# Start-up load order, staging plan and small-table semaphores of the fused four-layer kernel

A Trainium2 kernel in raw Bass, reviewed for correctness before it was run.

## The reference

~~~python
import numpy as np
import jax
import jax.numpy as jnp
def _softmax(x, axis=-1):
    return jax.nn.softmax(x, axis=axis)
def _gelu(x):
    return jax.nn.gelu(x, approximate=True)
def _silu(x):
    return jax.nn.silu(x)
def _sigmoid(x):
    return jax.nn.sigmoid(x)
def _layernorm(x, axis=-1, eps=1e-05):
    m = jnp.mean(x, axis=axis, keepdims=True)
    v = jnp.var(x, axis=axis, keepdims=True)
    return (x - m) / jnp.sqrt(v + eps)
def _scatter_add(tgt, idx, src, axis=0):
    return tgt.at[idx].add(src)
def _segment_sum(src, seg, n):
    return jax.ops.segment_sum(src, seg, n)
kernel_name = 'mk_cond_resid_d4_seqx_r2_c711b4'
def setup_inputs(seed: int=0):
    np.random.seed(seed)
    _w = jnp.asarray
    def _rec_inputs():
        import jax
        import jax.numpy as jnp
        _rk = jax.random.key(seed)
        x = -0.0003929 + 0.9999 * jax.random.normal(jax.random.fold_in(_rk, 1), (2, 2048, 512), jnp.float32)
        _lenS = 2048 - jax.random.randint(jax.random.fold_in(_rk, 7), (2,), 0, max(1, 2048 // 4) + 1, jnp.int32)
        _lenS2 = 2048 - jax.random.randint(jax.random.fold_in(_rk, 8), (2,), 0, max(1, 2048 // 4) + 1, jnp.int32)
        itok_B_0_63 = jax.random.randint(jax.random.fold_in(_rk, 11), (2,), 0, 64, jnp.int32)
        itok_B_0_7 = jax.random.randint(jax.random.fold_in(_rk, 12), (2,), 0, 8, jnp.int32)
        itok_B_0_8 = jax.random.randint(jax.random.fold_in(_rk, 13), (2,), 0, 9, jnp.int32)
        itok_B_0_3 = jax.random.randint(jax.random.fold_in(_rk, 14), (2,), 0, 4, jnp.int32)
        return (x, itok_B_0_63, itok_B_0_7, itok_B_0_8, itok_B_0_3)
    x, itok_B_0_63, itok_B_0_7, itok_B_0_8, itok_B_0_3 = _rec_inputs()
    def _L0_cond_setup():
        import jax, jax.numpy as jnp
        import numpy as np
        NUM_CATEGORIES = 64
        INPUT_DIM = 512
        HIDDEN_DIM = 512
        B = 128
        S = 64
        key = jax.random.key(seed)
        kx, kc, kw = jax.random.split(key, 3)
        x = jax.random.normal(kx, (B, S, INPUT_DIM), dtype=jnp.float32)
        cat_ids = jax.random.randint(kc, (B,), 0, NUM_CATEGORIES, dtype=jnp.int32)
        W = 0.02 * jax.random.normal(kw, (NUM_CATEGORIES, INPUT_DIM, HIDDEN_DIM), dtype=jnp.float32)
        b = jnp.zeros((NUM_CATEGORIES, HIDDEN_DIM), dtype=jnp.float32)
        return {'x': x, 'cat_ids': cat_ids, 'W': W, 'b': b}
    _L0_cond_all = _L0_cond_setup()
    _L0_cond_in = {k: v for k, v in _L0_cond_all.items() if k in ('W', 'b')}
    del _L0_cond_all
    def _L1_cond_setup():
        import jax, jax.numpy as jnp
        import numpy as np
        B, S, D, F = (32, 256, 512, 2048)
        R_COMMON, R_DOMAIN, E = (16, 16, 8)
        ALPHA = 2.0
        def _expert_lora(x, expert_ids, Wa, Wb):
            Ab = Wa[expert_ids]
            Bb = Wb[expert_ids]
            low = jnp.einsum('bsd,brd->bsr', x, Ab)
            return ALPHA * jnp.einsum('bsr,bor->bso', low, Bb)
        key = jax.random.key(seed)
        ks = jax.random.split(key, 12)
        sd = lambda k, shape: jax.random.normal(k, shape, dtype=jnp.float32) * (1.0 / np.sqrt(shape[-1]))
        return {'hidden_states': jax.random.normal(ks[0], (B, S, D), dtype=jnp.float32), 'expert_ids': jax.random.randint(ks[1], (B,), 0, E, dtype=jnp.int32), 'wi': sd(ks[2], (F, D)), 'wo': sd(ks[3], (D, F)), 'common_wi_a': sd(ks[4], (R_COMMON, D)), 'common_wi_b': sd(ks[5], (F, R_COMMON)), 'common_wo_a': sd(ks[6], (R_COMMON, F)), 'common_wo_b': sd(ks[7], (D, R_COMMON)), 'experts_wi_a': sd(ks[8], (E, R_DOMAIN, D)), 'experts_wi_b': sd(ks[9], (F, R_DOMAIN)) * jnp.ones((E, 1, 1)) * 0.0 + sd(ks[9], (E, F, R_DOMAIN)), 'experts_wo_a': sd(ks[10], (E, R_DOMAIN, F)), 'experts_wo_b': sd(ks[11], (E, D, R_DOMAIN))}
    _L1_cond_all = _L1_cond_setup()
    _L1_cond_in = {k: v for k, v in _L1_cond_all.items() if k in ('wi', 'wo', 'common_wi_a', 'common_wi_b', 'common_wo_a', 'common_wo_b', 'experts_wi_a', 'experts_wi_b', 'experts_wo_a', 'experts_wo_b')}
    del _L1_cond_all
    def _L2_cond_setup():
        import jax, jax.numpy as jnp
        import numpy as np
        LN_EPS = 1e-05
        key = jax.random.key(seed)
        ks = jax.random.split(key, 8)
        B, S, H, A, L = (32, 1024, 512, 128, 10)
        return {'hidden_states': jax.random.normal(ks[0], (B, S, H), dtype=jnp.float32), 'language_ids': jax.random.randint(ks[1], (B,), 0, L, dtype=jnp.int64), 'W1': jax.random.normal(ks[2], (L, H, A), dtype=jnp.float32) * (1.0 / np.sqrt(H)), 'b1': jnp.zeros((L, A), dtype=jnp.float32), 'W2': jax.random.normal(ks[3], (L, A, H), dtype=jnp.float32) * (1.0 / np.sqrt(A)), 'b2': jnp.zeros((L, H), dtype=jnp.float32), 'gamma': jnp.ones((L, H), dtype=jnp.float32), 'beta': jnp.zeros((L, H), dtype=jnp.float32)}
    _L2_cond_all = _L2_cond_setup()
    _L2_cond_in = {k: v for k, v in _L2_cond_all.items() if k in ('W1', 'b1', 'W2', 'b2', 'gamma', 'beta')}
    del _L2_cond_all
    def _L3_cond_setup():
        import jax, jax.numpy as jnp
        import numpy as np
        D = 512
        RANK = 16
        ALPHA = 16.0
        SCALING = ALPHA / RANK
        N_LANG = 4
        B, S = (32, 1024)
        key = jax.random.key(seed)
        k1, k2, k3, k4, k5 = jax.random.split(key, 5)
        x = jax.random.normal(k1, (B, S, D), dtype=jnp.float32)
        language_ids = jax.random.randint(k2, (B,), 0, N_LANG, dtype=jnp.int32)
        lora_A = jax.random.normal(k3, (N_LANG, RANK, D), dtype=jnp.float32) * 0.02
        lora_B = jax.random.normal(k4, (N_LANG, D, RANK), dtype=jnp.float32) * 0.02
        lang_embed = jax.random.normal(k5, (N_LANG, D), dtype=jnp.float32) * 0.02
        return {'x': x, 'language_ids': language_ids, 'lora_A': lora_A, 'lora_B': lora_B, 'lang_embed': lang_embed}
    _L3_cond_all = _L3_cond_setup()
    _L3_cond_in = {k: v for k, v in _L3_cond_all.items() if k in ('lora_A', 'lora_B', 'lang_embed')}
    del _L3_cond_all
    return {'x': x, 'itok_B_0_63': itok_B_0_63, 'itok_B_0_7': itok_B_0_7, 'itok_B_0_8': itok_B_0_8, 'itok_B_0_3': itok_B_0_3, 'L0_cond_W': _L0_cond_in['W'], 'L0_cond_b': _L0_cond_in['b'], 'L1_cond_wi': _L1_cond_in['wi'], 'L1_cond_wo': _L1_cond_in['wo'], 'L1_cond_common_wi_a': _L1_cond_in['common_wi_a'], 'L1_cond_common_wi_b': _L1_cond_in['common_wi_b'], 'L1_cond_common_wo_a': _L1_cond_in['common_wo_a'], 'L1_cond_common_wo_b': _L1_cond_in['common_wo_b'], 'L1_cond_experts_wi_a': _L1_cond_in['experts_wi_a'], 'L1_cond_experts_wi_b': _L1_cond_in['experts_wi_b'], 'L1_cond_experts_wo_a': _L1_cond_in['experts_wo_a'], 'L1_cond_experts_wo_b': _L1_cond_in['experts_wo_b'], 'L2_cond_W1': _L2_cond_in['W1'], 'L2_cond_b1': _L2_cond_in['b1'], 'L2_cond_W2': _L2_cond_in['W2'], 'L2_cond_b2': _L2_cond_in['b2'], 'L2_cond_gamma': _L2_cond_in['gamma'], 'L2_cond_beta': _L2_cond_in['beta'], 'L3_cond_lora_A': _L3_cond_in['lora_A'], 'L3_cond_lora_B': _L3_cond_in['lora_B'], 'L3_cond_lang_embed': _L3_cond_in['lang_embed']}
def reference(x, itok_B_0_63, itok_B_0_7, itok_B_0_8, itok_B_0_3, L0_cond_W, L0_cond_b, L1_cond_wi, L1_cond_wo, L1_cond_common_wi_a, L1_cond_common_wi_b, L1_cond_common_wo_a, L1_cond_common_wo_b, L1_cond_experts_wi_a, L1_cond_experts_wi_b, L1_cond_experts_wo_a, L1_cond_experts_wo_b, L2_cond_W1, L2_cond_b1, L2_cond_W2, L2_cond_b2, L2_cond_gamma, L2_cond_beta, L3_cond_lora_A, L3_cond_lora_B, L3_cond_lang_embed):
    import jax
    import jax.numpy as jnp
    def _L0_cond_ref(x, cat_ids, W, b):
        import jax, jax.numpy as jnp
        import numpy as np
        NUM_CATEGORIES = 64
        INPUT_DIM = 512
        HIDDEN_DIM = 512
        B = 128
        S = 64
        selected_W = W[cat_ids]
        selected_b = b[cat_ids]
        out = jnp.einsum('bsd,bdh->bsh', x, selected_W) + selected_b[:, None, :]
        return out
    def _L1_cond_ref(hidden_states, expert_ids, wi, wo, common_wi_a, common_wi_b, common_wo_a, common_wo_b, experts_wi_a, experts_wi_b, experts_wo_a, experts_wo_b):
        import jax, jax.numpy as jnp
        import numpy as np
        B, S, D, F = (32, 256, 512, 2048)
        R_COMMON, R_DOMAIN, E = (16, 16, 8)
        ALPHA = 2.0
        def _expert_lora(x, expert_ids, Wa, Wb):
            Ab = Wa[expert_ids]
            Bb = Wb[expert_ids]
            low = jnp.einsum('bsd,brd->bsr', x, Ab)
            return ALPHA * jnp.einsum('bsr,bor->bso', low, Bb)
        x = hidden_states
        hidden_i = jnp.einsum('bsd,fd->bsf', x, wi)
        hidden_i += ALPHA * jnp.einsum('bsr,fr->bsf', jnp.einsum('bsd,rd->bsr', x, common_wi_a), common_wi_b)
        hidden_i += _expert_lora(x, expert_ids, experts_wi_a, experts_wi_b)
        hidden_i = jax.nn.relu(hidden_i)
        hidden_o = jnp.einsum('bsf,df->bsd', hidden_i, wo)
        hidden_o += ALPHA * jnp.einsum('bsr,dr->bsd', jnp.einsum('bsf,rf->bsr', hidden_i, common_wo_a), common_wo_b)
        hidden_o += _expert_lora(hidden_i, expert_ids, experts_wo_a, experts_wo_b)
        return hidden_o
    def _L2_cond_ref(hidden_states, language_ids, W1, b1, W2, b2, gamma, beta):
        import jax, jax.numpy as jnp
        import numpy as np
        LN_EPS = 1e-05
        w1 = W1[language_ids]
        w2 = W2[language_ids]
        h = jnp.einsum('bsh,bha->bsa', hidden_states, w1) + b1[language_ids][:, None, :]
        h = jax.nn.relu(h)
        adapted = jnp.einsum('bsa,bah->bsh', h, w2) + b2[language_ids][:, None, :]
        x = hidden_states + adapted
        mean = jnp.mean(x, axis=-1, keepdims=True)
        var = jnp.mean(jnp.square(x - mean), axis=-1, keepdims=True)
        normed = (x - mean) * jax.lax.rsqrt(var + LN_EPS)
        return normed * gamma[language_ids][:, None, :] + beta[language_ids][:, None, :]
    def _L3_cond_ref(x, language_ids, lora_A, lora_B, lang_embed):
        import jax, jax.numpy as jnp
        import numpy as np
        D = 512
        RANK = 16
        ALPHA = 16.0
        SCALING = ALPHA / RANK
        N_LANG = 4
        B, S = (32, 1024)
        A = lora_A[language_ids]
        Bm = lora_B[language_ids]
        emb = lang_embed[language_ids]
        t = jnp.einsum('bsd,brd->bsr', x, A)
        lora_out = jnp.einsum('bsr,bdr->bsd', t, Bm) * SCALING
        return lora_out + emb[:, None, :]
    x = x + _L0_cond_ref(x, itok_B_0_63, L0_cond_W, L0_cond_b)
    x = x + _L1_cond_ref(x, itok_B_0_7, L1_cond_wi, L1_cond_wo, L1_cond_common_wi_a, L1_cond_common_wi_b, L1_cond_common_wo_a, L1_cond_common_wo_b, L1_cond_experts_wi_a, L1_cond_experts_wi_b, L1_cond_experts_wo_a, L1_cond_experts_wo_b)
    x = x + _L2_cond_ref(x, itok_B_0_8, L2_cond_W1, L2_cond_b1, L2_cond_W2, L2_cond_b2, L2_cond_gamma, L2_cond_beta)
    x = x + _L3_cond_ref(x, itok_B_0_3, L3_cond_lora_A, L3_cond_lora_B, L3_cond_lang_embed)
    return x
_drawn_inputs = setup_inputs
def setup_inputs(seed=0):
    import zlib
    import numpy as np
    out = dict(_drawn_inputs(seed))
    spreads = {'L0_cond_b': (0.0, 0.1),
     'L2_cond_b1': (0.0, 2.0),
     'L2_cond_b2': (0.0, 2.0),
     'L2_cond_gamma': (1.0, 0.6),
     'L2_cond_beta': (0.0, 0.629)}
    factors = {'L3_cond_lang_embed': 23.443}
    for name, (base, spread) in spreads.items():
        noise = np.random.default_rng([zlib.crc32(name.encode()), seed]).standard_normal(out[name].shape)
        drawn = base * np.exp(spread * noise) if base else spread * noise
        out[name] = jnp.asarray(drawn.astype(out[name].dtype))
    for name, factor in factors.items():
        out[name] = (out[name] * factor).astype(out[name].dtype)
    return out
~~~

## The kernel before

This version passed the check below.

Parts that the change does not touch are left out, as marked.

~~~python
from contextlib import ExitStack
import concourse.bass as bass
from concourse import mybir
F32 = mybir.dt.float32
F16 = mybir.dt.float16
I32 = mybir.dt.int32
ALU = mybir.AluOpType
ACT = mybir.ActivationFunctionType
P = 128
D = 512
F = 2048
NB = 2
T = 512
GROUPS = 8
PASSES = GROUPS + 1
HALF = T // 2
QUARTER = T // 4
PER_SEQ = GROUPS // NB
DC = D // P
FC = F // P
RANK = 16
R2 = 2 * RANK
R6 = 3 * R2
W0_SCALE = 64.0
HIDDEN_SCALE = 16.0
WO_SCALE = 64.0
LORA_ALPHA = 2.0
WI_B_SCALE = 4.0
WI_A_SCALE = LORA_ALPHA * HIDDEN_SCALE / WI_B_SCALE
WO_B_SCALE = 4.0
WO_A_SCALE = LORA_ALPHA * WO_SCALE / WO_B_SCALE
W1_SCALE = 32.0
W2_SCALE = 16.0
A3_SCALE = 64.0
B3_SCALE = 64.0
LN_EPS = 1e-5
STAGE_SLOTS = 6
HIDDEN_SLOTS = 3
SUM_SLOTS = 2
WARM_UPS = 20
B2_AT, GAMMA_AT, BETA_AT, B1_AT, VEC2 = 0, DC, 2 * DC, 3 * DC, 3 * DC + 1
def staging_plan():
    plan = {(0, -1): [("W0", 0, k) for k in range(DC)]
            + [("WiA", 0, 0), ("WiB", 0, 0), ("WoB", 0, 0), ("WoA", 0, 0)]
            + [("w", 0, u) for u in range(4)]}
    later = [("W1", 0, 0), ("W2", 0, 0), ("B3", 0, 0)] + [("W0", 1, k) for k in range(DC)]
    later += [("WiA", 1, 0), ("WoB", 1, 0)] + [(n, 1, j) for j in range(4) for n in ("WiB", "WoA")]
    later += [("W1", 1, 0), ("W2", 1, 0), ("B3", 1, 0)]
    for k in range(FC):
        plan[0, k] = [("w", 0, 2 * k + 4), ("w", 0, 2 * k + 5)] if k < FC - 2 else []
        if k in (1, 5, 9):
            plan[0, k] += [("WiB", 0, k // 4 + 1), ("WoA", 0, k // 4 + 1)]
        elif k > 1:
            plan[0, k] += later[:2]
            later = later[2:]
    assert not later
    plan[PER_SEQ, -1] = [("w", 1, u) for u in range(4)]
    for k in range(FC - 2):
        plan[PER_SEQ, k] = [("w", 1, 2 * k + 4), ("w", 1, 2 * k + 5)]
    return plan
def build(nc, x, ids, w0, b0, wi, wo, wi_a, wi_b, wo_a, wo_b, w1, w2, vec2, a3, b3, emb, out):
    plan = staging_plan()
    order = [item for place in plan.values() for item in place]
    at = {item: n for n, item in enumerate(order)}
    plain = [item for item in order if item[0] != "w"]
    plain_at = {item: n for n, item in enumerate(plain)}
    ctx = ExitStack()
    with ctx:
        def sb(name, shape, dt=F32):
            return ctx.enter_context(nc.sbuf_tensor(name, shape, dt))
        def sem(name):
            return ctx.enter_context(nc.semaphore(name))
        wi_h, wi_l = (sb(f"wi_{p}", [P, FC, DC, P], F16) for p in "hl")
        wo_h, wo_l = (sb(f"wo_{p}", [P, FC, D], F16) for p in "hl")
        w0_h, w0_l = (sb(f"w0_{p}", [P, NB, DC, D], F16) for p in "hl")
        w1_h, w1_l = (sb(f"w1_{p}", [P, NB, DC, P], F16) for p in "hl")
        w2_h, w2_l = (sb(f"w2_{p}", [P, NB, D], F16) for p in "hl")
        wi_a_s = sb("wi_a_s", [R6, NB, D], F16)
        wi_b_s = sb("wi_b_s", [R6, NB, F], F16)
        wo_a_s = sb("wo_a_s", [R6, NB, F], F16)
        wo_b_s = sb("wo_b_s", [R6, NB, D], F16)
        a3_s = sb("a3_s", [P, NB, DC, R2], F16)
        b3_s = sb("b3_s", [R6, NB, D], F16)
        stage = sb("stage", [P, STAGE_SLOTS, D])
        wsum = sb("wsum", [P, SUM_SLOTS, D])
        x_in = sb("x_in", [P, DC, T])
        x_h, x_l = (sb(f"x_{p}", [P, DC, T], F16) for p in "hl")
        x1 = sb("x1", [P, DC, T])
        x1_h, x1_l = (sb(f"x1_{p}", [P, DC, T], F16) for p in "hl")
        hid_h, hid_l = (sb(f"hid_{p}", [P, HIDDEN_SLOTS, T], F16) for p in "hl")
        x2 = sb("x2", [P, DC, T])
        x23_h, x23_l = (sb(f"x23_{p}", [P, DC, T], F16) for p in "hl")
        y = sb("y", [P, DC, T])
        o = sb("o", [P, DC, T])
        up_h, up_l = (sb(f"up_{p}", [P, T], F16) for p in "hl")
        total = sb("total", [P, T])
        up = total
        total_h, total_l = (sb(f"total_{p}", [P, T], F16) for p in "hl")
        rstd = sb("rstd", [P, T])
        low_s = sb("low_s", [R6, T], F16)
        b0_s = sb("b0_s", [P, NB, DC])
        vec2_s = sb("vec2_s", [P, NB, VEC2])
        emb_s = sb("emb_s", [P, NB, DC])
        a3_in = sb("a3_in", [P, NB, DC, RANK])
        ids_s = sb("ids_s", [1, 4 * NB], I32)
        ident = sb("ident", [P, P])
        ones = sb("ones", [P, P], F16)
        eps = sb("eps", [P, 1])
        acc = [ctx.enter_context(nc.psum_tensor(f"acc{m}", [P, T], F32)) for m in range(DC)]
        hid = [ctx.enter_context(nc.psum_tensor(f"hid{m}", [P, T], F32)) for m in range(2)]
        side = ctx.enter_context(nc.psum_tensor("side", [P, T], F32))
        merge = ctx.enter_context(nc.psum_tensor("merge", [P, T], F32))
        l0_bank = [hid[0], hid[1], hid[0], hid[1]]
        whole = (slice(0, T), side, [side])
        half = (slice(0, HALF), side, [side])
        parts = [(slice(0, QUARTER), hid[0], [acc[0], acc[1], side]),
                 (slice(QUARTER, HALF), hid[1], [acc[2], acc[3], merge])]
        def merge_bank(b, u):
            return side if b == 0 and u % 2 else merge
        small_in = sem("small_in")
        x0_in = [sem(f"x0_in{c}") for c in range(DC)]
        x_loaded = sem("x_loaded")
        stage_in = [sem(f"stage_in{n}") for n in range(STAGE_SLOTS)]
        stored = sem("stored")
        l0_done = sem("l0_done")
        hid_done = sem("hid_done")
        chunk_done = sem("chunk_done")
        acc_done = sem("acc_done")
        up_done = sem("up_done")
        down_done = sem("down_done")
        stat_done = [sem(f"stat_done{n}") for n in range(2)]
        low_done = sem("low_done")
        lora_done = sem("lora_done")
        merge_done = sem("merge_done")
        x_high = sem("x_high")
        x1_full = sem("x1_full")
        hid_high = sem("hid_high")
        x2_high = sem("x2_high")
        up_full = sem("up_full")
        adapted = sem("adapted")
        total_high = [sem(f"total_high{n}") for n in range(2)]
        squared = sem("squared")
        std_done = sem("std_done")
        scaled = sem("scaled")
        x3_high = sem("x3_high")
        low_high = sem("low_high")
        out_biased = sem("out_biased")
        plain_high = sem("plain_high")
        a3_high = sem("a3_high")
        merged_high = sem("merged_high")
        eye_added = sem("eye_added")
        tile_done = sem("tile_done")
        a3_low = sem("a3_low")
        x_low = sem("x_low")
        x1_high = sem("x1_high")
        x1_low = sem("x1_low")
        hid_low = sem("hid_low")
        x2_full = sem("x2_full")
        x2_low = sem("x2_low")
        up_low = sem("up_low")
        y_full = sem("y_full")
        summed = [sem(f"summed{n}") for n in range(2)]
        total_low = [sem(f"total_low{n}") for n in range(2)]
        centred = sem("centred")
        rstd_done = sem("rstd_done")
        normed = sem("normed")
        x3_full = sem("x3_full")
        x3_low = sem("x3_low")
        low_low = sem("low_low")
        out_ready = sem("out_ready")
        const_set = sem("const_set")
        warm_set = sem("warm_set")
# ... lines 173 to 184 left out
                return W2_SCALE, src, w2_h[:, b, :], w2_l[:, b, :], slice(0, P)
            dst, scale, first = {
                "WiA": (wi_a_s[:, b, :], WI_A_SCALE, 2 * R2), "WiB": (wi_b_s[:, b, t], WI_B_SCALE, R2),
                "WoA": (wo_a_s[:, b, t], WO_A_SCALE, 2 * R2), "WoB": (wo_b_s[:, b, :], WO_B_SCALE, R2),
                "B3": (b3_s[:, b, :], B3_SCALE, 2 * R2)}[name]
            return scale, src[0:R6], dst, dst, slice(first, first + R2)
        @block.sync
        def _(sp):
            sp.dma_start(ids_s[:, :], ids[:, :]).then_inc(stored, 16)
            for c in range(2):
                sp.dma_start(x_in[:, c, :], x[0, :, c, :]).then_inc(x0_in[c], 16)
            sp.wait_ge(stored, 16)
            def chosen(n, rows):
                return [sp.value_load(ids_s[0:1, NB * n + b:NB * n + b + 1], min_val=0, max_val=rows - 1)
                        for b in range(NB)]
            cat = chosen(0, w0.shape[0])
            def load_stage(item):
                name, b, k = item
                t = slice(k * D, (k + 1) * D)
                n = at[item]
                slot = n % STAGE_SLOTS
                rows = P
                if name == "w":
                    src = wi[k // 2] if k % 2 == 0 else wo[k // 2]
                elif name == "W0":
                    src = w0[cat[b], k * P:(k + 1) * P, :]
                elif name == "W1":
                    src = w1[language[b]]
                elif name == "W2":
                    src = w2[language[b]]
                else:
                    rows = R6
                    src = {"WiA": lambda: wi_a[expert[b]], "WiB": lambda: wi_b[expert[b], :, t],
                           "WoA": lambda: wo_a[expert[b], :, t], "WoB": lambda: wo_b[expert[b]],
                           "B3": lambda: b3[lora[b]]}[name]()
                if n >= STAGE_SLOTS:
                    sp.wait_ge(tile_done, n - STAGE_SLOTS + 1)
                sp.dma_start(stage[0:rows, slot, :], src).then_inc(stage_in[slot], 16)
            def load_x(s):
                sp.wait_ge(x_low, DC * s)
                sp.dma_start(x_in[:, :, :], x[s]).then_inc(x_loaded, 16)
            def store(t, group, first, where):
                cols = where[0]
                for m in range(DC):
                    sp.wait_ge(out_ready, DC * t + m + 1)
                    sp.dma_start(out[group, :, m, first:first + cols.stop - cols.start], o[:, m, cols])\
                        .then_inc(stored, 16)
            for item in plan[0, -1][:DC]:
                load_stage(item)
                if item[2] < 2:
                    c = item[2] + 2
                    sp.dma_start(x_in[:, c, :], x[0, :, c, :]).then_inc(x0_in[c], 16)
            expert = chosen(1, wi_a.shape[0])
            for item in plan[0, -1][DC:DC + 2]:
                load_stage(item)
            language = chosen(2, w1.shape[0])
            lora = chosen(3, a3.shape[0])
            for b in range(NB):
                sp.dma_start(b0_s[:, b, :], b0[cat[b]]).then_inc(small_in, 16)
                sp.dma_start(vec2_s[:, b, :], vec2[language[b]]).then_inc(small_in, 16)
                sp.dma_start(emb_s[:, b, :], emb[lora[b]]).then_inc(small_in, 16)
                sp.dma_start(a3_in[:, b, :, :], a3[lora[b]]).then_inc(small_in, 16)
            for item in plan[0, -1][DC + 2:]:
                load_stage(item)
            load_x(1)
            for k in range(FC):
                for item in plan[0, k]:
                    load_stage(item)
            with sp.Fori(1, PER_SEQ) as s:
                load_x(s + 1)
                store(s - 1, s - 1, 0, whole)
            for k in range(-1, FC - 2):
                for item in plan[PER_SEQ, k]:
                    load_stage(item)
            load_x(PER_SEQ + 1)
            store(PER_SEQ - 1, PER_SEQ - 1, 0, whole)
            with sp.Fori(PER_SEQ + 1, GROUPS - 1) as s:
                load_x(s + 1)
                store(s - 1, s - 1, 0, whole)
            store(GROUPS - 2, GROUPS - 2, 0, whole)
            store(GROUPS - 1, GROUPS - 1, 0, half)
            for h in range(2):
                store(GROUPS + h, GROUPS - 1, HALF + h * QUARTER, parts[h])
            sp.wait_ge(stored, 16 + 16 * DC * (PASSES + 1))
        @block.gpsimd
        def _(pool):
            pool.memset(ident[:, :], 0.0).then_inc(const_set, 1)
            pool.memset(ones[:, :], 1.0 / D).then_inc(const_set, 1)
            pool.memset(eps[:, :], LN_EPS).then_inc(const_set, 1)
            pool.wait_ge(const_set, 1)
            pool.affine_select(out=ident[:, :], in_=ident[:, :], compare_op=ALU.not_equal, fill=1.0,
                               base=0, pattern=[[-1, P]], channel_multiplier=1).then_inc(const_set, 1)
            for item in order:
                if item[0] == "w":
                    _, b, u = item
                    n = 2 * FC * b + u
                    pool.wait_ge(merged_high, n + 1)
                    src = wsum[:, n % SUM_SLOTS, :]
                    high, low = ((w[:, u // 2].rearrange("p c f -> p (c f)") if u % 2 == 0 else v[:, u // 2, :])
                                 for w, v in ((wi_h, wo_h), (wi_l, wo_l)))
                    pool.tensor_tensor(low, src, high, ALU.subtract).then_inc(merged_low, 1)
        @block.tensor
        def _(pe):
            def three(dst, weights, data, first=True, last=True):
                (wh, wl), (xh, xl) = weights, data
                pe.matmul(dst, wh, xh, start=first, stop=False)
                pe.matmul(dst, wh, xl, start=False, stop=False)
                return pe.matmul(dst, wl, xh, start=False, stop=last)
            def merge_lora(b, u):
                k = u // 2
                before = ("w", b, u - 2 + b)
                if before in at:
                    pe.wait_ge(tile_done, at[before] + 1)
                bank = merge_bank(b, u)
                part = k * P // D
                for item in ([("WiA", b, 0), ("WiB", b, part)] if u % 2 == 0 else [("WoA", b, part), ("WoB", b, 0)]):
                    pe.wait_ge(tile_done, at[item] + 1)
                f = slice(k * P, (k + 1) * P)
                if u % 2 == 0:
                    for c in range(DC):
                        d = slice(c * P, (c + 1) * P)
# ... lines 306 to 430 left out
                            statistic(t, (k - 5) // 3, tail)
                        if k == 13:
                            lora_low(t, tail_b, tail)
                        if k in (14, 15):
                            lora_up(t, tail_b, 2 * (k - 14), tail)
                    if k >= 2:
                        second_product(s, b, k - 2, cols, prep, tail)
                    if prep and k < FC - 2:
                        merge_lora(b, 2 * k + 5)
                    if tail:
                        if k == 2:
                            adapter_down(t, tail_b, 2, tail)
                        if k in (14, 15):
                            lora_up(t, tail_b, 2 * (k - 14) + 1, tail)
            pe.wait_ge(warm_set, 1)
            with pe.Fori(0, WARM_UPS // 4):
                for _ in range(4):
                    pe.matmul(side[:, :], hid_h[:, 0, 0:P], hid_h[:, 0, :], start=True, stop=True)
            pe.wait_ge(const_set, 4)
            step(0, 0, True)
            with pe.Fori(1, PER_SEQ) as s:
                step(s, 0, False, whole, 0)
            step(PER_SEQ, 1, True, whole, 0)
            with pe.Fori(PER_SEQ + 1, GROUPS - 1) as s:
                step(s, 1, False, whole, 1)
            step(GROUPS - 1, 1, False, whole, 1, half[0], GROUPS - 1, half[0])
            step(GROUPS, 1, False, half, 1, half[0], GROUPS - 1, slice(HALF, T))
            t, b = PASSES - 1, NB - 1
            for h in range(2):
                adapter_up(t + h, b, parts[h])
            for h in range(2):
                for m in range(DC):
                    adapter_down(t + h, b, m, parts[h])
            for n in range(2):
                for h in range(2):
                    statistic(t + h, n, parts[h])
            for h in range(2):
                lora_low(t + h, b, parts[h])
            for h in range(2):
                for m in range(DC):
                    lora_up(t + h, b, m, parts[h])
        @block.scalar
        def _(act):
            def high_plain(item):
                n = at[item]
                if item[0] == "W0":
                    act.wait_ge(eye_added, DC * item[1] + item[2] + 1)
                else:
                    act.wait_ge(stage_in[n % STAGE_SLOTS], 16 * (n // STAGE_SLOTS + 1))
                scale, src, high, _, _ = plain_tile(item)
                act.activation(high, src, ACT.Copy, scale=scale).then_inc(plain_high, 1)
            def high_a3(b):
                act.wait_ge(small_in, 16 * 4 * NB)
                act.activation(a3_s[:, b, :, 0:RANK], a3_in[:, b, :, :], ACT.Copy, scale=A3_SCALE)\
                    .then_inc(a3_high, 1)
            def high_merged(b, u):
                n = 2 * FC * b + u
                act.wait_ge(tile_done, at["w", b, u] + 1)
                high = wi_h[:, u // 2].rearrange("p c f -> p (c f)") if u % 2 == 0 else wo_h[:, u // 2, :]
                act.activation(high, wsum[:, n % SUM_SLOTS, :], ACT.Copy).then_inc(merged_high, 1)
            def split_x(s):
                act.wait_ge(x_loaded, 16 * s)
                for c in range(DC):
                    act.activation(x_h[:, c, :], x_in[:, c, :], ACT.Copy).then_inc(x_high, 1)
            def high_x2(t, where):
                cols = where[0]
                for m in range(DC):
                    act.wait_ge(x2_full, DC * t + m + 1)
                    act.activation(x23_h[:, m, cols], x2[:, m, cols], ACT.Copy).then_inc(x2_high, 1)
            def leave_layer0(s, b, m, banks, cols):
                act.wait_ge(l0_done, DC * s + m + 1)
                act.activation(x1[:, m, cols], banks[m][:, cols], ACT.Identity, bias=b0_s[:, b, m:m + 1],
                               scale=1.0 / W0_SCALE).then_inc(x1_full, 1)
            def adapter_relu(t, b, where):
                act.wait_ge(up_done, t + 1)
                cols, bank = where[:2]
                for dst in (up, up_h):
                    act.activation(dst[:, cols], bank[:, cols], ACT.Relu, bias=vec2_s[:, b, B1_AT:B1_AT + 1],
                                   scale=1.0 / W1_SCALE).then_inc(up_full, 1)
            def high_hidden(s, k, cols):
                act.wait_ge(hid_done, FC * s + k + 1)
                if k >= HIDDEN_SLOTS:
                    act.wait_ge(chunk_done, (FC - 1) * s + k - HIDDEN_SLOTS + 1)
                act.activation(hid_h[:, k % HIDDEN_SLOTS, cols], hid[k % 2][:, cols], ACT.Relu).then_inc(hid_high, 1)
            def leave_adapter(t, b, m, where):
                act.wait_ge(down_done, DC * t + m + 1)
                cols, bank = where[0], where[2][m % len(where[2])]
                act.activation(y[:, m, cols], bank[:, cols], ACT.Identity, bias=vec2_s[:, b, B2_AT + m:B2_AT + m + 1],
                               scale=1.0 / W2_SCALE).then_inc(adapted, 1)
            def high_total(t, n, where):
                cols = where[0]
                act.wait_ge(summed[n], 3 * t + 3)
                act.activation(total_h[:, cols], total[:, cols], ACT.Copy).then_inc(total_high[n], 1)
            def square(t, group, where):
                cols = where[0]
                act.wait_ge(stored, 16 + 16 * DC * group)
                for m in range(DC):
                    act.wait_ge(centred, DC * t + m + 1)
                    act.activation(o[:, m, cols], y[:, m, cols], ACT.Square).then_inc(squared, 1)
            def std(t, where):
                cols, bank = where[:2]
                act.wait_ge(stat_done[1], t + 1)
                act.activation(rstd[:, cols], bank[:, cols], ACT.Sqrt, bias=eps[:, :]).then_inc(std_done, 1)
            def scale_and_shift(t, b, where):
                cols = where[0]
# ... lines 536 to 555 left out
            def plain(b, k):
                for item in plan[PER_SEQ * b, k]:
                    if item[0] == "B3":
                        high_a3(item[1])
                    if item[0] != "w":
                        high_plain(item)
            def step(s, b, prep, tail=None, tail_b=None, cols=whole[0], more=True):
                t = s - 1
                if tail:
                    high_x2(t, tail)
                    for m in range(DC):
                        leave_layer0(s, b, m, l0_bank, cols)
                        if prep:
                            high_merged(b, m)
                    adapter_relu(t, tail_b, tail)
                else:
                    high_merged(b, 0)
                    for m in range(DC):
                        leave_layer0(s, b, m, acc, cols)
                    high_merged(b, 1)
                    high_merged(b, 2)
                for k in range(FC):
                    high_hidden(s, k, cols)
                    if k == 0 and not tail:
                        high_merged(b, 3)
                    if prep and k < FC - 2:
                        high_merged(b, 2 * k + 4)
                    if tail:
                        if k in (1, 2, 3):
                            leave_adapter(t, tail_b, (0, 1, 3)[k - 1], tail)
                        if k in (3, 6):
                            high_total(t, (k - 3) // 3, tail)
                        if k == 5:
                            square(t, t, tail)
                        if k == 8:
                            std(t, tail)
                        if k == 9:
                            scale_and_shift(t, tail_b, tail)
                        if k == 10:
                            high_x3(t, tail)
                        if k == 13:
                            high_low_rank(t, tail)
                        if k in (14, 15):
                            leave_lora(t, tail_b, 2 * (k - 14), tail)
                    if prep and k < FC - 2:
                        high_merged(b, 2 * k + 5)
                    if tail:
                        if k == 2:
                            leave_adapter(t, tail_b, 2, tail)
                        if k in (14, 15):
                            leave_lora(t, tail_b, 2 * (k - 14) + 1, tail)
                    if prep and (PER_SEQ * b, k) in plan:
                        plain(b, k)
                    if k == 13 and more:
                        split_x(s + 1)
            for c, item in enumerate(plan[0, -1][:DC]):
                act.wait_ge(x0_in[c], 16)
                act.activation(x_h[:, c, :], x_in[:, c, :], ACT.Copy).then_inc(x_high, 1)
                high_plain(item)
            for item in plan[0, -1][DC:2 * DC]:
                high_plain(item)
            act.wait_ge(small_in, 16 * 4 * NB)
            act.wait_ge(const_set, 4)
            step(0, 0, True)
            with act.Fori(1, PER_SEQ) as s:
                step(s, 0, False, whole, 0)
            step(PER_SEQ, 1, True, whole, 0)
            with act.Fori(PER_SEQ + 1, GROUPS - 1) as s:
                step(s, 1, False, whole, 1)
            step(GROUPS - 1, 1, False, whole, 1, half[0], False)
            step(GROUPS, 1, False, half, 1, half[0], False)
            t, b = PASSES - 1, NB - 1
            for h in range(2):
                high_x2(t + h, parts[h])
            for h in range(2):
                adapter_relu(t + h, b, parts[h])
            for h in range(2):
                for m in range(DC):
                    leave_adapter(t + h, b, m, parts[h])
            for h in range(2):
                high_total(t + h, 0, parts[h])
            for h in range(2):
                square(t + h, t, parts[h])
            for h in range(2):
                high_total(t + h, 1, parts[h])
            for h in range(2):
                std(t + h, parts[h])
            for h in range(2):
                scale_and_shift(t + h, b, parts[h])
            for h in range(2):
                high_x3(t + h, parts[h])
            for h in range(2):
                high_low_rank(t + h, parts[h])
            for h in range(2):
                for m in range(DC):
                    leave_lora(t + h, b, m, parts[h])
        @block.vector
        def _(dve):
            def add_eye(item):
                _, b, c = item
                n = at[item]
                dve.wait_ge(stage_in[n % STAGE_SLOTS], 16 * (n // STAGE_SLOTS + 1))
                part = stage[:, n % STAGE_SLOTS, c * P:(c + 1) * P]
                dve.tensor_tensor(part, part, ident[:, :], ALU.add).then_inc(eye_added, 1)
            def low_plain(item):
                dve.wait_ge(plain_high, plain_at[item] + 1)
                scale, src, high, low, rows = plain_tile(item)
                dve.scalar_tensor_tensor(low[rows], src[rows], scale, high[rows], ALU.mult, ALU.subtract)\
                    .then_inc(tile_done, 1)
            def low_a3(b):
                dve.wait_ge(a3_high, b + 1)
                dve.scalar_tensor_tensor(a3_s[:, b, :, RANK:R2], a3_in[:, b, :, :], A3_SCALE, a3_s[:, b, :, 0:RANK],
                                         ALU.mult, ALU.subtract).then_inc(a3_low, 1)
            def sum_unit(b, u):
                n = 2 * FC * b + u
                slot = at["w", b, u]
                dve.wait_ge(stage_in[slot % STAGE_SLOTS], 16 * (slot // STAGE_SLOTS + 1))
# ... lines 673 to 682 left out
            def leave_layer1(t, m, done, where):
                cols = where[0]
                dve.wait_ge(acc_done, done)
                dve.scalar_tensor_tensor(x2[:, m, cols], acc[m][:, cols], 1.0 / (HIDDEN_SCALE * WO_SCALE),
                                         x1[:, m, cols], ALU.mult, ALU.add).then_inc(x2_full, 1)
            def low_x2(t, m, where):
                cols = where[0]
                dve.wait_ge(x2_high, DC * t + m + 1)
# ... lines 691 to 722 left out
                cols = where[0]
                dve.wait_ge(total_high[n], t + 1)
                dve.tensor_tensor(total_l[:, cols], total[:, cols], total_h[:, cols], ALU.subtract)\
                    .then_inc(total_low[n], 1)
            def centre(t, where):
                cols, bank = where[:2]
                dve.wait_ge(stat_done[0], t + 1)
                for m in range(DC):
                    dve.tensor_tensor(y[:, m, cols], y[:, m, cols], bank[:, cols], ALU.subtract).then_inc(centred, 1)
            def invert(t, where):
                cols = where[0]
                dve.wait_ge(std_done, t + 1)
                dve.reciprocal(rstd[:, cols], rstd[:, cols]).then_inc(rstd_done, 1)
            def normalise(t, where):
                cols = where[0]
                dve.wait_ge(rstd_done, t + 1)
                for m in range(DC):
                    dve.tensor_tensor(y[:, m, cols], y[:, m, cols], rstd[:, cols], ALU.mult).then_inc(normed, 1)
            def add_x3(t, where):
                cols = where[0]
                for m in range(DC):
                    dve.wait_ge(scaled, DC * t + m + 1)
                    dve.tensor_tensor(y[:, m, cols], y[:, m, cols], x2[:, m, cols], ALU.add).then_inc(x3_full, 1)
            def low_x3(t, where):
                cols = where[0]
                for m in range(DC):
                    dve.wait_ge(x3_high, DC * t + m + 1)
                    dve.tensor_tensor(x23_l[:, m, cols], y[:, m, cols], x23_h[:, m, cols], ALU.subtract)\
                        .then_inc(x3_low, 1)
            def low_low_rank(t, where):
                cols, bank = where[:2]
                dve.wait_ge(low_high, 2 * t + 2)
                dve.tensor_tensor(low_s[R2:2 * R2, cols], bank[0:R2, cols], low_s[0:R2, cols], ALU.subtract)\
                    .then_inc(low_low, 1)
            def add_out(t, m, where):
                cols = where[0]
                dve.wait_ge(out_biased, DC * t + m + 1)
                dve.tensor_tensor(o[:, m, cols], o[:, m, cols], y[:, m, cols], ALU.add).then_inc(out_ready, 1)
            def plain(b, k):
                for item in plan[PER_SEQ * b, k]:
                    if item[0] == "W0":
                        add_eye(item)
                    if item[0] == "B3":
                        low_a3(item[1])
                    if item[0] != "w":
                        low_plain(item)
            def step(s, b, prep, tail=None, cols=whole[0], more=True):
                t = s - 1
                if tail:
                    for m in range(DC):
                        leave_layer1(t, m, DC * t + m + 1, tail)
                    for m in range(DC):
                        if prep:
                            sum_unit(b, m)
                        low_x2(t, m, tail)
                        split_x1(s, m, cols)
                else:
                    sum_unit(b, 0)
                    for m in range(DC):
                        split_x1(s, m, cols)
                    sum_unit(b, 1)
                    sum_unit(b, 2)
                for k in range(FC):
                    if k == 0 and not tail:
                        sum_unit(b, 3)
                    if prep and k < FC - 2:
                        sum_unit(b, 2 * k + 4)
                    low_hidden(s, k, cols)
                    if tail:
                        if k == 0:
                            adapter_low(t, tail)
                        if k in (2, 3):
                            for m in (2 * k - 4, 2 * k - 3):
                                add_x2(t, m, tail)
                                if m:
                                    add_chunk(t, 0, m, tail)
                        if k == 5:
                            centre(t, tail)
                        if k == 6:
                            for m in range(1, DC):
                                add_chunk(t, 1, m, tail)
                        if k in (4, 7):
                            low_total(t, (k - 4) // 3, tail)
                        if k == 8:
                            invert(t, tail)
                        if k == 9:
                            normalise(t, tail)
                        if k == 10:
                            add_x3(t, tail)
                        if k == 11:
                            low_x3(t, tail)
                        if k == 13:
                            low_low_rank(t, tail)
                        if k == 14:
                            add_out(t, 0, tail)
                        if k == 15:
                            for m in range(1, DC):
                                add_out(t, m, tail)
                    if prep and k < FC - 2:
                        sum_unit(b, 2 * k + 5)
                    if prep and (PER_SEQ * b, k) in plan:
                        plain(b, k)
                    if k == 13 and more:
                        split_x(s + 1)
            dve.memset(hid_h[:, 0, :], 0.0).then_inc(warm_set, 1)
            dve.wait_ge(const_set, 4)
            for c, item in enumerate(plan[0, -1][:DC]):
                add_eye(item)
                dve.wait_ge(x_high, c + 1)
                dve.tensor_tensor(x_l[:, c, :], x_in[:, c, :], x_h[:, c, :], ALU.subtract).then_inc(x_low, 1)
                low_plain(item)
            for item in plan[0, -1][DC:2 * DC]:
                low_plain(item)
            step(0, 0, True)
# ... lines 837 to 847 left out
            for h in range(2):
                for m in range(DC):
                    low_x2(t + h, m, parts[h])
            for h in range(2):
                adapter_low(t + h, parts[h])
# ... lines 853 to 878 left out
def kernel(x, itok_B_0_63, itok_B_0_7, itok_B_0_8, itok_B_0_3, L0_cond_W, L0_cond_b, L1_cond_wi, L1_cond_wo,
# ... lines 880 to 896 left out
    arrays = {
        "x": lay(x.reshape(GROUPS, T, DC, P), 0, 3, 2, 1),
        "ids": np.ascontiguousarray(np.concatenate([np.asarray(v) for v in (
            itok_B_0_63, itok_B_0_7, itok_B_0_8, itok_B_0_3)]).reshape(1, 4 * NB)),
        "w0": np.ascontiguousarray(L0_cond_W),
        "b0": np.ascontiguousarray(columns(L0_cond_b)),
        "wi": lay(wi.reshape(FC, P, DC, P), 0, 3, 2, 1).reshape(FC, P, D),
        "wo": lay(wo, 1, 0).reshape(FC, P, D),
# ... lines 905 to 918 left out
    args = [nc.dram_tensor(name, a.shape, mybir.dt.from_np(a.dtype), kind="ExternalInput").ap()
            for name, a in arrays.items()]
    out = nc.dram_tensor("out", (GROUPS, P, DC, T), F32, kind="ExternalOutput").ap()
# ... lines 922 to 925 left out
~~~

## The change

The edit shortens the start of the first group. Only the layer-0 bias of sequence 0 is loaded early, on its own semaphore `b0_in`; the other small tables and the next `x` load are issued after the first weight tiles. The LoRA chunks `WiB` and `WoA` of sequence 0 are staged one trip earlier, so that they are ready before the merges that need them. In the step that both prepares weights and finishes the previous group, the vector engine splits `x2` before it sums a weight unit.

~~~diff
--- before.py
+++ after.py
@@ -37,8 +37,9 @@
 STAGE_SLOTS = 6
 HIDDEN_SLOTS = 3
 SUM_SLOTS = 2
 WARM_UPS = 20
+SMALL_LOADS = 16 * (4 * NB - 1)
 B2_AT, GAMMA_AT, BETA_AT, B1_AT, VEC2 = 0, DC, 2 * DC, 3 * DC, 3 * DC + 1
 def staging_plan():
     plan = {(0, -1): [("W0", 0, k) for k in range(DC)]
             + [("WiA", 0, 0), ("WiB", 0, 0), ("WoB", 0, 0), ("WoA", 0, 0)]
@@ -47,9 +48,9 @@
     later += [("WiA", 1, 0), ("WoB", 1, 0)] + [(n, 1, j) for j in range(4) for n in ("WiB", "WoA")]
     later += [("W1", 1, 0), ("W2", 1, 0), ("B3", 1, 0)]
     for k in range(FC):
         plan[0, k] = [("w", 0, 2 * k + 4), ("w", 0, 2 * k + 5)] if k < FC - 2 else []
-        if k in (1, 5, 9):
+        if k in (0, 4, 8):
             plan[0, k] += [("WiB", 0, k // 4 + 1), ("WoA", 0, k // 4 + 1)]
         elif k > 1:
             plan[0, k] += later[:2]
             later = later[2:]
@@ -116,8 +117,9 @@
         parts = [(slice(0, QUARTER), hid[0], [acc[0], acc[1], side]),
                  (slice(QUARTER, HALF), hid[1], [acc[2], acc[3], merge])]
         def merge_bank(b, u):
             return side if b == 0 and u % 2 else merge
+        b0_in = sem("b0_in")
         small_in = sem("small_in")
         x0_in = [sem(f"x0_in{c}") for c in range(DC)]
         x_loaded = sem("x_loaded")
         stage_in = [sem(f"stage_in{n}") for n in range(STAGE_SLOTS)]
@@ -233,24 +235,24 @@
                 load_stage(item)
                 if item[2] < 2:
                     c = item[2] + 2
                     sp.dma_start(x_in[:, c, :], x[0, :, c, :]).then_inc(x0_in[c], 16)
+            sp.dma_start(b0_s[:, 0, :], b0[cat[0]]).then_inc(b0_in, 16)
             expert = chosen(1, wi_a.shape[0])
-            for item in plan[0, -1][DC:DC + 2]:
+            for item in plan[0, -1][DC:]:
                 load_stage(item)
             language = chosen(2, w1.shape[0])
             lora = chosen(3, a3.shape[0])
+            sp.dma_start(b0_s[:, 1, :], b0[cat[1]]).then_inc(small_in, 16)
             for b in range(NB):
-                sp.dma_start(b0_s[:, b, :], b0[cat[b]]).then_inc(small_in, 16)
                 sp.dma_start(vec2_s[:, b, :], vec2[language[b]]).then_inc(small_in, 16)
                 sp.dma_start(emb_s[:, b, :], emb[lora[b]]).then_inc(small_in, 16)
                 sp.dma_start(a3_in[:, b, :, :], a3[lora[b]]).then_inc(small_in, 16)
-            for item in plan[0, -1][DC + 2:]:
-                load_stage(item)
-            load_x(1)
             for k in range(FC):
                 for item in plan[0, k]:
                     load_stage(item)
+                if k == 3:
+                    load_x(1)
             with sp.Fori(1, PER_SEQ) as s:
                 load_x(s + 1)
                 store(s - 1, s - 1, 0, whole)
             for k in range(-1, FC - 2):
@@ -479,9 +481,9 @@
                     act.wait_ge(stage_in[n % STAGE_SLOTS], 16 * (n // STAGE_SLOTS + 1))
                 scale, src, high, _, _ = plain_tile(item)
                 act.activation(high, src, ACT.Copy, scale=scale).then_inc(plain_high, 1)
             def high_a3(b):
-                act.wait_ge(small_in, 16 * 4 * NB)
+                act.wait_ge(small_in, SMALL_LOADS)
                 act.activation(a3_s[:, b, :, 0:RANK], a3_in[:, b, :, :], ACT.Copy, scale=A3_SCALE)\
                     .then_inc(a3_high, 1)
             def high_merged(b, u):
                 n = 2 * FC * b + u
@@ -613,11 +615,12 @@
                 act.activation(x_h[:, c, :], x_in[:, c, :], ACT.Copy).then_inc(x_high, 1)
                 high_plain(item)
             for item in plan[0, -1][DC:2 * DC]:
                 high_plain(item)
-            act.wait_ge(small_in, 16 * 4 * NB)
+            act.wait_ge(b0_in, 16)
             act.wait_ge(const_set, 4)
             step(0, 0, True)
+            act.wait_ge(small_in, SMALL_LOADS)
             with act.Fori(1, PER_SEQ) as s:
                 step(s, 0, False, whole, 0)
             step(PER_SEQ, 1, True, whole, 0)
             with act.Fori(PER_SEQ + 1, GROUPS - 1) as s:
@@ -771,11 +774,11 @@
                 if tail:
                     for m in range(DC):
                         leave_layer1(t, m, DC * t + m + 1, tail)
                     for m in range(DC):
+                        low_x2(t, m, tail)
                         if prep:
                             sum_unit(b, m)
-                        low_x2(t, m, tail)
                         split_x1(s, m, cols)
                 else:
                     sum_unit(b, 0)
                     for m in range(DC):
~~~

## The check

The check is the build for the chip, then a run in the instruction-level simulator with its race detector on. The run must end, and the outputs must be finite and agree with the reference within bounds. The ways it can end:

A. it passes
B. a data race: two accesses to the same memory (SBUF, PSUM or DRAM) that nothing orders, a PSUM bank conflict among them
C. a semaphore race: a wait that different increments can meet, or an increment or clear that is not ordered with a wait and can change what the wait sees
D. deadlock or hang: instructions wait on each other for ever, whether the build finds the cycle, the simulator stops, or the run times out
E. NaN or inf turns up in an output or on the way
F. wrong values: finite, but they differ from the reference by more than the check allows
G. a read of memory that was never written or still holds another tile's data, or an access out of bounds
H. the build refuses the kernel: no space, an operand or instruction that the hardware rules do not allow, or a check of the builder such as low-precision accumulation
I. the chip stops the program with an error

## The review, before the run

**Small tables: the first place to look.** `small_in` now receives `b0[cat[1]]` plus three loads for each of two sequences. That is 7 DMAs, or 112, and `SMALL_LOADS = 16 * (4 * NB - 1)` is 112. Several of these DMAs share the semaphore in flight. Both waits ask for the full total, which is the only safe value according to the Trainium skill's page "DMA: Bandwidth & Descriptors". `b0_in` gets one DMA and is waited at 16.

**Readers in step 0.** With `tail=None`, ACT runs `leave_layer0` with `b0_s[:, 0, ...]`, covered by `act.wait_ge(b0_in, 16)`. `high_a3` has its own `small_in` wait, and DVE's `low_a3` follows through `a3_high`. The visible readers of `vec2_s` (`adapter_relu`, `leave_adapter`) run only with a tail, after the new wait between `step(0, 0, True)` and the loop. `b0_s[:, 1, :]` is first read at step `PER_SEQ`. The early and late bias loads write disjoint bytes. A wait for the old 128 in an omitted line would hang, but both visible waits were converted.

**SP order and cycles.** All of `plan[0, -1][DC:]` now precedes the small loads. Its last item is n=11, which waits `tile_done >= 6`. Those six tiles are W0 0–3, WiA and WiB, finished in the DVE prologue. They need `const_set`, `x0_in`, `stage_in`, `eye_added`, `x_high` and `plain_high`, none of which depends on `small_in` or `b0_in`. `language` and `lora` are assigned later, but the early items are WiA/WiB/WoA/WoB and `w`, which use `expert` or no index; the dictionary holds lambdas.

**Staging plan.** Before, `later` was consumed at k=2,3,4,6,7,8,10,11,12,13; now it is consumed at 2,3,5,6,7,9,10,11,12,13. That is ten pairs for 20 items, so `assert not later` holds. `k // 4 + 1` still gives 1, 2, 3 for k=0, 4, 8.

The order is now w0–w3 (8–11), w4, w5, WiB1, WoA1 (12–15), w6, w7 (16, 17). DVE in step 0 increments `tile_done` as units 0–5, then `plain(0, 0)`, so the order matches. ACT and DVE both walk the same plan, so `plain_at` matches too.

The first consumer of chunk 1 is `merge_lora(0, 8)` at k=2 (unit 8 is f-chunk 4, part 1). Chunks 2 and 3 are needed at k=6 and k=10 and are staged at k=4 and k=8. Each arrives earlier than before and writes columns that earlier merges do not read.

**Stage reuse.** The load of item n waits `tile_done >= n - 5`, so a slot has one DMA in flight. WiB1 (n=14) waits for 9, which is unit 0.

**`load_x(1)` after k=3.** The last load before it is n=25, which waits `tile_done >= 20`, meaning up to unit 9, summed at k=2. Its own wait is `x_low >= 4`, met in the prologue after both readers of `x_in`. The consumer, `split_x(1)`, is at k=13 and waits `x_loaded` 16. No cycle results.

**DVE reordering: the place that deserves the least trust.** `low_x2` needs `x2_high`. ACT produces it in `high_x2`, first in its step, from `x2_full`, and DVE has already issued every `leave_layer1`. So `low_x2` cannot block on a sum unit or on `high_merged`.

For reuse of `x23_l`, the previous `lora_low` on PE comes before the `acc_done` that `leave_layer1` waits on. The steps without `prep` already rely on that ordering without any `sum_unit`. Sum units keep their relative order, so `tile_done` counts are unchanged.

**Other points.** `b0_in` adds one semaphore. Arithmetic, dtypes, shapes and PSUM assignments are untouched, and DMA shapes equal the earlier ones. The later `load_x` and `store` loops are unchanged.

Chances: A 93%, B 2%, C 1%, D 2%, E 0.3%, F 0.7%, G 0.5%, H 0.3%, I 0.2%.

Forecast: A.

## The result

The version passed the check.

## Which parts matter

Each of these was run through the same check:

- the change without its part at lines 237 to 243 (from `expert = chosen(1, wi_a.shape[0])`) of the kernel before: deadlocked ("DeadlockException: Deadlock detected! / simulate(): machine quiescent with 21 timeline(s) still parked — deadlock: /   core 0 I-201: parked on SemWait { wait: SyncWait { sync_type: semaphore, id: 143, ant_name: Some("tile_done"), wait_mode: sem_ge_imm, wait_value: Some(7), wait_reg: None }, receive_overhead_ns: 0 }")
- the change without its part at lines 253 to 483 (from `with sp.Fori(1, PER_SEQ) as s:`) of the kernel before: deadlocked ("DeadlockException: Deadlock detected! / simulate(): machine quiescent with 24 timeline(s) still parked — deadlock: /   core 0 I-1011: parked on SemWait { wait: SyncWait { sync_type: semaphore, id: 143, ant_name: Some("tile_done"), wait_mode: sem_ge_imm, wait_value: Some(27), wait_reg: None }, receive_overhead_ns: 12 }")
- the change without its part at lines 617 to 777 (from `act.wait_ge(small_in, 16 * 4 * NB)`) of the kernel before: deadlocked ("DeadlockException: Deadlock detected! / simulate(): machine quiescent with 25 timeline(s) still parked — deadlock: /   core 0 I-223: parked on SemWait { wait: SyncWait { sync_type: semaphore, id: 143, ant_name: Some("tile_done"), wait_mode: sem_ge_imm, wait_value: Some(10), wait_reg: None }, receive_overhead_ns: 0 }")

## Why

**Small-table count.** `small_in` gets one load of `b0[cat[1]]` and three loads for each of two sequences. That is 7 × 16 = 112, and `SMALL_LOADS = 16 * (4 * NB - 1)` is 112. Sequence 0's bias has its own `b0_in`, with one DMA and a wait for 16. Step 0 has no tail, so in the printed code ACT reads two of the small tables there: `b0_s[:, 0, ...]`, and `a3_in` in `high_a3`, which has its own `small_in` wait. `act.wait_ge(small_in, SMALL_LOADS)` stands before the first step with a tail.

Two of the part-left-out runs show a leftover wait for the old 128.

- **Lines 617 to 777 left out.** ACT waits for 128 on a semaphore that stops at 112, before `step(0, 0, True)`. DVE has finished eight plain tiles and issues `sum_unit(b, 0)`, the ninth. It then needs `split_x1`, whose input comes from ACT's `leave_layer0`. SP's load of n=15 asks for `tile_done >= 15 - 6 + 1 = 10`, and the tool printed 10.
- **Lines 253 to 483 left out.** `high_a3` waits for 128. With the new plan `("B3", 0, 0)` is n=24, in `plan[0, 3]`. ACT stops there, and DVE stops in `low_a3`, which comes before the `low_plain` of that item. `tile_done` stays at 24. The printed wait for 27 is tile n=26, `("w", 0, 12)`. It fits PE's `merge_lora(0, 14)`, whose `before` is that item, but the message does not name the engine. This part also holds the moved `load_x(1)`. Without that load `split_x(1)` would stop at k=13, but ACT stops earlier.

**Every staged tile is loaded once, in plan order.** SP now loads `plan[0, -1][DC:]` in one run, and the second loop over `[DC + 2:]` is gone. Without the part at lines 237 to 243, the first loop again stops after `WiA` and `WiB`, while the second loop stays deleted. Items 6 to 11 are then never loaded. SP goes on to n=12 and waits for `tile_done >= 7`, the printed value. The seventh increment needs DVE's `low_plain` of n=6, which needs ACT's `high_plain`. ACT waits for `stage_in[0]` at 32, where only n=0 has added 16. The next load on slot 0 is n=12 itself, behind SP's wait. `b0_in` would also never be raised, but ACT does not get that far.

**Small loads behind the weights.** The last item before them, n=11, waits for `tile_done >= 6`. DVE's prologue makes six without any small table, so no cycle forms.

**Plan shift.** `k in (0, 4, 8)` leaves twelve trips that run the `later[:2]` branch, and the first ten of them use up its 20 items, so `assert not later` holds. `k // 4 + 1` still gives 1, 2, 3. Chunk 1 is first needed by `merge_lora(0, 8)` at k=2. For the plain items, SP, ACT and DVE derive their order from the same plan.

**Moved `load_x(1)`.** The load before it, n=25, asks for 20 tiles, which is unit 9 at k=2. Its own wait is `x_low >= 4`, met in the prologue. Its reader is `split_x(1)` at k=13.

**DVE order.** In the printed calls of PE and ACT, only `step(PER_SEQ, ...)` has both `prep` and a tail; DVE's later calls are left out. There `low_x2` waits for `x2_high`. ACT issues `high_x2` first in its step, from `x2_full`, which DVE has already signalled four times in `leave_layer1`. If ACT put `high_merged` ahead of `high_x2`, DVE would block before its `sum_unit` and the two would hang (not run).

**Not settled.** No run isolates the plan shift, the later `load_x(1)` or the DVE order; the last shares a part with the `small_in` waits. Nothing shown measures whether the start became shorter.

## On a chip

The small-table wait asks for the full total of the DMAs that share `small_in`. The Trainium skill's "DMA: Bandwidth & Descriptors" says that a DMA's data has all landed once its full 16 has arrived, and 112 is reached when all seven have added theirs, so landing order on a chip should not matter there. How much time the new load order saves on a chip rests on nothing shown.

## The review in hindsight

The forecast was right. The step that decided it was counting `small_in` to 7 × 16 = 112 and checking that both visible waits had been converted; the review added that a leftover wait for 128 would hang, and two of the part-left-out runs did just that. It also checked that `plan[0, -1][DC:]` is loaded whole before the small tables and that n=11 waits for only six tiles. The run without the part at lines 237 to 243 breaks exactly that loading.

The place it trusted least, the order of `low_x2` and `sum_unit`, was closed by ACT's `high_x2` coming first and by the steps without `prep`. No run tests that place by itself, so the pass supports the argument without isolating it. No real flaw shows in the counts.

## What to carry to other kernels

When a load moves from one semaphore to another, recount the first semaphore's total and find every wait for it: here a single wait left at 128 against 112 stopped the whole machine. When loads are regrouped, check that each staged item is still issued exactly once and before any load whose slot wait depends on it. The wait a deadlock report prints may be far from the cause, so work back from its value to the last increment that could happen.
